# A change to a kernel

A Trainium2 kernel in raw Bass. Each change is traced through the code before it is run; then its result is given, and at the end why.

## The inputs

From the reference program:

~~~python
kernel_name = 'mk_early_fusion_d1_tok_img1024_r4_a6e3a4'
~~~

The reference program's inputs, by name, type and shape:

~~~text
x: float32 [32, 3, 96, 96]
txt: float32 [32, 77, 256]
L0_tok_W: float32 [256, 768]
L0_tok_b: float32 [256]
L0_tok_cls_token: float32 [1, 1, 256]
L0_tok_pos_enc: float32 [1, 37, 256]
L0_attn_Wq: float32 [256, 1024]
L0_attn_Wk: float32 [256, 1024]
L0_attn_Wv: float32 [256, 1024]
L0_attn_Wo: float32 [1024, 256]
L0_ffn_router_w: float32 [256, 8]
L0_ffn_router_b: float32 [8]
L0_ffn_w1: float32 [8, 256, 1024]
L0_ffn_b1: float32 [8, 1024]
L0_ffn_w2: float32 [8, 1024, 256]
L0_ffn_b2: float32 [8, 256]
~~~

## The kernel

This version passes the check below. Parts that the changes do not touch are left out, as marked.

~~~python
from contextlib import ExitStack
import concourse.bass as bass
from concourse import mybir
F32 = mybir.dt.float32
F32R = mybir.dt.float32r
BF16 = mybir.dt.bfloat16
I32 = mybir.dt.int32
ALU = mybir.AluOpType
ACT = mybir.ActivationFunctionType
AX = mybir.AxisListType
B, CH, IMG = 32, 3, 96
PX = 16
NPS = IMG // PX
NP = NPS * NPS
TXT = 77
T = 1 + NP + TXT
D = 256
H, DK = 16, 64
HD = H * DK
E, HID = 8, 1024
TOPK = 2
CAP = -(-B * T * 5 // (4 * E))
EPS = 1e-5
SCALE = DK ** -0.5
NEG = -3.0e38
OUT_OF_RANGE = 16384.0
GB = 4
G = B // GB
GT = GB * T
KC = D // 128
HP = H // 2
PAIRS = HP * GB // 2
PR = CH * PX
HPX = PX // 2
ROW = 272
GATE0, ID = D, D + E
CT = CAP // T
MC = HID // 128
SPLIT_N = (288, CAP - 288)
FIRST_TILES = SPLIT_N[0] // T
SLOT_PARTS = ((0, 3), (3, CT - 3))
XJOBS = [(k, part) for part in SLOT_PARTS for k in range(KC)]
EB = 5
ROUTE_PARTS = (2, 5, 5, 6, 5, 5)
ROUTE_STEPS = sum(ROUTE_PARTS)
CONSTS, SMALL = 9, 64
PIX_ROWS = 16 * CH * GB
TOKENS = 16 * (2 + GB)
assert CAP == CT * T and GT <= 512 and IMG == NPS * PX
def build(nc, x, txt, tokW, tok_b, cls_token, pos_enc, Wq, Wk, Wv, Wo,
          router_w, router_b, w1, b1, w2, b2, out, slots):
    ctx = ExitStack()
    with ctx:
        def sem(name):
            return ctx.enter_context(nc.semaphore(name))
        base_addr = -(-nc.sbuf_base // 32) * 32
        used = [base_addr]
        def place(name, shape, dt=F32):
            size = 2 if dt == BF16 else 4
            for n in shape[1:]:
                size *= n
            t = nc.alloc_sbuf_tensor_at(name, shape, dt, offset=used[0])
            used[0] += -(-size // 32) * 32
            return t
        ident = place("ident", [128, 128])
        b1T = place("b1T", [128, E * MC])
        stage_a = place("stage_a", [128, 2048])
        stage_b = place("stage_b", [128, 2048])
        neg_half = place("neg_half", [T, GB])
        shared = used[0]
        mask = place("mask", [T, T])
        upto = place("upto", [T, T], BF16)
# ... lines 73 to 75 left out
        io8 = place("io8", [T, GB, E])
        wqkv_hi = place("wqkv_hi", [128, KC, 3 * HD], F32R)
        wqkv_lo = place("wqkv_lo", [128, KC, 3 * HD], F32R)
        wo_hi = place("wo_hi", [128, HP, D], F32R)
        wo_lo = place("wo_lo", [128, HP, D], F32R)
        embW = place("embW", [2 * PR, HPX, D])
        pix = place("pix", [2 * PR, GB, NPS, IMG])
        embT = place("embT", [128, KC, GB * NP])
        emb = place("emb", [2 * NP, 2, D])
        base = place("base", [T, D])
        hraw = place("hraw", [T, GB, D])
        xn = place("xn", [T, GB, D])
        hx = place("hx", [T, GB, D])
        h2 = place("h2", [T, GB, D])
        xT_hi = place("xT_hi", [128, KC, GT], F32R)
        xT_lo = place("xT_lo", [128, KC, GT], F32R)
        qT = place("qT", [128, 2, GT])
        kT = place("kT", [128, 2, GB, 2, T])
        vv = place("vv", [T, GB, HD])
        sm = place("sm", [T, 2, 4, T])
        pr = place("pr", [T, 4, 4, T])
        pT = place("pT", [T, 2, 4, T])
        oT_at = used[0]
        oT_hi = place("oT_hi", [128, HP, GT], F32R)
        oT_lo = place("oT_lo", [128, HP, GT], F32R)
        oT_end = used[0]
        x2T = place("x2T", [128, KC, GT])
        rows = place("rows", [T, GB, ROW])
# ... lines 104 to 128 left out
        before = place("before", [T, GB + 1, E], BF16)
# ... lines 130 to 133 left out
        slot = place("slot", [T, TOPK, GB], I32)
        tokid = place("tokid", [T, GB])
        tokid_i = place("tokid_i", [T, GB], I32)
        attention_end = used[0]
        used[0] = oT_at
        tok_raw = place("tok_raw", [128, KC, CH * PX * PX])
        b1_raw = place("b1_raw", [E * MC, 128])
        fill = place("fill", [T, CT, ROW])
# ... lines 142 to 149 left out
        hid_hi = place("hid_hi", [128, MC, CAP], F32R)
        hid_lo = place("hid_lo", [128, MC, CAP], F32R)
        gl = place("gl", [128, 4, SPLIT_N[0]])
        xs = place("xs", [T, CT, ROW])
        xsT_hi = place("xsT_hi", [128, KC, CAP], F32R)
        xsT_lo = place("xsT_lo", [128, KC, CAP], F32R)
        gate = place("gate", [T, CT])
        dest = place("dest", [T, CT], I32)
        ysum = place("ysum", [T, CT, D])
        yout = place("yout", [T, CT, D])
        assert used[0] <= nc.sbuf_usable_end, used[0]
        def psum(name):
            return ctx.enter_context(nc.psum_tensor(name, [128, 512], F32))
        bank = [psum(f"bank{i}") for i in range(3)]
        score_bank = [psum(f"score_bank{i}") for i in range(2)]
        pT_bank = psum("pT_bank")
        o_bank = [psum(f"o_bank{i}") for i in range(2)]
        ident_zero, ident_done = sem("ident_zero"), sem("ident_done")
        mask_zero, consts_done = sem("mask_zero"), sem("consts_done")
        fill_done, base_zero, key_pad = sem("fill_done"), sem("base_zero"), sem("key_pad")
        tokW_in, b1_in, small_in = sem("tokW_in"), sem("b1_in"), sem("small_in")
        stage_a_in, stage_b_in = sem("stage_a_in"), sem("stage_b_in")
        stage_a_hi, stage_b_hi = sem("stage_a_hi"), sem("stage_b_hi")
        stage_a_lo, stage_b_lo = sem("stage_a_lo"), sem("stage_b_lo")
        rows_in, pix_in, tokens_in = sem("rows_in"), sem("pix_in"), sem("tokens_in")
        embedded, embT_done = sem("embedded"), sem("embT_done")
        slots_cleared, out_set = sem("slots_cleared"), sem("out_set")
        filled = sem("filled")
        act_drained, dve_drained = sem("act_drained"), sem("dve_drained")
        scores_done, max_done, bias_done = sem("scores_done"), sem("max_done"), sem("bias_done")
        exp_done, recip_done, normed = sem("exp_done"), sem("recip_done"), sem("normed")
        pT_done, pT_copied = sem("pT_done"), sem("pT_copied")
        o_done, o_hi, o_lo = sem("o_done"), sem("o_hi"), sem("o_lo")
        based, first_based, hx_done = sem("based"), sem("first_based"), sem("hx_done")
        stats1, moments1, vareps1, rstd1_done, xn_done = (sem(n) for n in ("stats1", "moments1", "vareps1", "rstd1_done", "xn_done"))
        stats2, moments2, vareps2, rstd2_done, xn2_done = (sem(n) for n in ("stats2", "moments2", "vareps2", "rstd2_done", "xn2_done"))
        routed, lexp_done = sem("routed"), sem("lexp_done")
        dispatched = sem("dispatched")
        waits_passed = sem("waits_passed")
        b2_in, slots_in, meta_done = sem("b2_in"), sem("slots_in"), sem("meta_done")
        w1_hi_done, w1_lo_done, w2_hi_done, w2_lo_done = (sem(n) for n in ("w1_hi_done", "w1_lo_done", "w2_hi_done", "w2_lo_done"))
        w1_in, w2_in = sem("w1_in"), sem("w2_in")
        e_filled, gelu_done, hid_hi_done, hid_done = (sem(n) for n in ("e_filled", "gelu_done", "hid_hi_done", "hid_done"))
        xs_hi, xs_done, y_done, gated, added = (sem(n) for n in ("xs_hi", "xs_done", "y_done", "gated", "added"))
        block = ctx.enter_context(nc.Block())
        START = ([("W", "a")] * 4 + [("B", "d"), ("E", "d")] + [("X", "ad")] * 2
                 + [("V", "a"), ("V", "d")] * GB + [("Q", "d"), ("K", "ad"), ("Q", "d")])
        AT_E, AT_Y, AT_L, AT_X = 1, 8, 12, 13
        V_FIRST = {AT_X + 1: (0,), AT_X + 2: (1, 2), AT_X + 3: (3,)}
        V_SECOND = {PAIRS + 1: (0, 1), PAIRS + 2: (2, 3)}
# ... lines 200 to 202 left out
        WO_AT, WO_PARTS = 4, 4
        ROUTE_AT = {AT_L + 3: 1, PAIRS: 2, PAIRS + 1: 3, PAIRS + 2: 4}
        LAST_QK = PAIRS - 3
        def next_qk(n):
            return "KQ"[n % 2], n // 2 + 1 + n % 2
# ... lines 208 to 229 left out
        START_JOBS = []
        seen = {}
        for name, by in START:
            START_JOBS.append((name, seen.get(name, 0), by))
            seen[name] = seen.get(name, 0) + 1
        END_JOBS = [("Y", 0, "a"), ("Y", 1, "d"), ("L", 0, "d"), ("C", 0, "d")]
        FIRST, STEADY, LAST = body_jobs(True, False), body_jobs(False, False), body_jobs(False, True)
        def count(jobs, engine=None):
            return sum(1 for j in jobs if engine is None or engine in j[2])
        def before_body(g, engine=None):
            n = count(START_JOBS, engine)
            if isinstance(g, int) and g == 0:
                return n
            n += count(FIRST, engine)
            k = count(STEADY, engine)
            return (g * k) + (n - k)
        def sequence(g):
            if isinstance(g, int) and g == 0:
                return START_JOBS + FIRST, len(START_JOBS)
            own = LAST if isinstance(g, int) and g == G - 1 else STEADY
            prev = START_JOBS + FIRST + STEADY
            return prev + own, len(prev)
        class Jobs:
            def __init__(self, where):
                if isinstance(where, str) and where == "start":
                    self.seq, self.at, self.g = START_JOBS, 0, None
                elif isinstance(where, str):
                    self.seq = START_JOBS + FIRST + STEADY * (G - 2) + LAST + END_JOBS
                    self.at, self.g = len(self.seq) - len(END_JOBS), None
                else:
                    self.seq, self.at = sequence(where)
                    self.g = where
            def index(self, name, k):
                for i in range(self.at, len(self.seq)):
                    if self.seq[i][:2] == (name, k):
                        return i
                raise KeyError((name, k))
            def bank(self, name, k):
                return bank[self.index(name, k) % len(bank)]
            def total(self, i, engine=None):
                own = count(self.seq[self.at:i + 1], engine) if i >= self.at else -count(self.seq[i + 1:self.at], engine)
                if self.g is None:
                    return count(self.seq[:i + 1], engine)
                return before_body(self.g, engine) + own
            def last_before(self, name, k):
                return max(i for i in range(self.at) if self.seq[i][:2] == (name, k))
            def filled(self, name, k):
                return self.total(self.index(name, k))
            def emptied(self, i):
                sems = {"a": act_drained, "d": dve_drained}
                return [(sems[e], self.total(i, e)) for e in self.seq[i][2]]
            def drained(self, name, k):
                return self.emptied(self.index(name, k))
            def bank_free(self, name, k):
                i = self.index(name, k) - len(bank)
                return self.emptied(i) if i >= 0 else []
        NF, NX = 2 * MC, len(XJOBS)
        EJ = NF + NX + CT
        ebanks = bank + o_bank
        def ebank(j):
            return ebanks[j % EB]
        def e_count(e, j, last=False):
            return EJ * e + (NX + j + 1 - (NX if last and j >= NF + NX else 0))
        def pair(g, n):
            return g * PAIRS + n
        def wait_all(eng, waits):
            for s, v in waits:
                eng.wait_ge(s, v)
        def halves(out_ap, a, b, start, stop, pe):
            pe.matmul(out_ap, a[0], b[0], start=start, stop=False)
            pe.matmul(out_ap, a[0], b[1], start=False, stop=False)
            return pe.matmul(out_ap, a[1], b[0], start=False, stop=stop)
        def wait_apart(eng, *waits):
            for s, v in waits:
                eng.wait_ge(s, v)
            if not all(isinstance(v, int) for _, v in waits):
                eng.sem_inc(waits_passed, 1)
        def attention_over(eng):
            eng.wait_ge(dispatched, 16 * TOPK * B)
            eng.wait_ge(out_set, 16 * G)
        @block.sync
        def _(sp):
            def load_pixels(g):
                for c in range(CH):
                    for b in range(GB):
                        src = x[bass.ds(GB * g + b, 1), c].rearrange("b (n r) w -> r (b n) w", r=PX)
                        sp.dma_start(pix[2 * PX * c:2 * PX * (c + 1):2, b, :, :], src).then_inc(rows_in, 16)
                sp.wait_ge(rows_in, PIX_ROWS * (g + 1))
                flat = pix[:, :, :, :].rearrange("p b n w -> p (b n w)")
                sp.dma_start(flat[1:2 * PR:2, 0:GB * NPS * IMG - HPX], flat[0:2 * PR:2, HPX:]).then_inc(pix_in, 16)
            def load_text(g):
                sp.dma_start(hraw[1 + NP:T, :, :], txt[bass.ts(g, GB)].rearrange("b t d -> t b d")).then_inc(tokens_in, 16)
                sp.dma_start(hraw[0:1, :, :], cls_token.broadcast_to([1, GB, D])).then_inc(tokens_in, 16)
            def place_patches():
                for b in range(GB):
                    p0 = (b % 2) * NP
                    sp.dma_start(hraw[1:1 + NP, b, :], emb[p0:p0 + NP, b // 2, :]).then_inc(tokens_in, 16)
            def set_out(g):
                sp.dma_start(out[bass.ts(g, GT), :].rearrange("(b t) d -> t b d", t=T), h2[:, :, :]).then_inc(out_set, 16)
            sp.dma_start(tok_raw[:, :, :], tokW.rearrange("(c p) f -> p c f", p=128)).then_inc(tokW_in, 16)
            load_pixels(0)
            load_text(0)
            sp.dma_start(stage_b[:, :].rearrange("p (c n) -> p c n", c=KC), Wq.rearrange("(c p) n -> p c n", p=128)).then_inc(stage_b_in, 16)
            jobs = Jobs("start")
            wait_all(sp, jobs.drained("E", 0))
            place_patches()
            load_pixels(1)
            sp.wait_ge(fill_done, 2)
            for e in range(E):
                sp.dma_start(slots[e * CAP:(e + 1) * CAP, :].rearrange("(t p) r -> p t r", p=T), fill[:, :, :]).then_inc(slots_cleared, 16)
            sp.dma_start(out[B * T:B * T + CAP, :].rearrange("(t p) r -> p t r", p=T), fill[:, :, 0:D]).then_inc(slots_cleared, 16)
            sp.wait_ge(stage_b_lo, 1)
            sp.dma_start(stage_b[:, :].rearrange("p (c n) -> p c n", c=HP), Wo.rearrange("(c p) n -> p c n", p=128)).then_inc(stage_b_in, 16)
            def body(g, first=False, last=False):
                jobs = Jobs(g)
                if not last and not (isinstance(g, int) and g == G - 2):
                    sp.wait_ge(embedded, g + 2)
                    load_pixels(g + 2)
                if not last:
                    sp.wait_ge(hx_done, 2 * g + 2)
                    load_text(g + 1)
# ... lines 351 to 363 left out
            set_out(G - 1)
            sp.wait_ge(stage_a_lo, 2)
            sp.wait_ge(stage_b_lo, 1 + WO_PARTS)
            def load_w1(e):
                sp.dma_start(stage_a[:, :].rearrange("p (c n) -> p c n", c=KC), w1[bass.ds(e, 1)].rearrange("e (c p) n -> p (e c) n", p=128)).then_inc(w1_in, 16)
            def load_w2(e):
                sp.dma_start(stage_b[:, :].rearrange("p (c n) -> p c n", c=MC), w2[bass.ds(e, 1)].rearrange("e (c p) n -> p (e c) n", p=128)).then_inc(w2_in, 16)
            def load_slots(e):
                sp.dma_start(xs[:, :, :], slots[bass.ts(e, CAP), :].rearrange("(t p) r -> p t r", p=T)).then_inc(slots_in, 16)
# ... lines 373 to 379 left out
            def expert(e, last=False):
                sp.wait_ge(meta_done, 2 * e + 2)
                if not last:
                    load_slots(e + 1)
                sp.wait_ge(w2_lo_done, 4 * e + 4)
                if not last:
                    load_w2(e + 1)
                if not last and not (isinstance(e, int) and e == E - 2):
                    sp.wait_ge(w1_lo_done, 4 * e + 8)
                    load_w1(e + 2)
# ... lines 390 to 395 left out
        def _(pool):
            def after(*waits):
                wait_apart(pool, *waits)
# ... lines 399 to 411 left out
            pool.memset(neg_half[:, :], -0.5).then_inc(consts_done, 1)
            pool.memset(rows[:, :, :], 0.0).then_inc(consts_done, 1)
            pool.memset(before[:, 0, :], 0.0).then_inc(consts_done, 1)
            pool.wait_ge(mask_zero, 2)
# ... lines 416 to 423 left out
            pool.wait_ge(small_in, SMALL)
            pool.tensor_tensor(base[0:1 + NP, :], base[0:1 + NP, :], brow[0:1 + NP, :], ALU.add).then_inc(consts_done, 1)
            def add_base(g, half):
                if half == 0:
                    after((tokens_in, TOKENS * (g + 1)), (consts_done, CONSTS))
                b = slice(2 * half, 2 * half + 2)
                pool.tensor_tensor(hraw[:, b, :], hraw[:, b, :], base[:, None, :].broadcast_to([T, 2, D]), ALU.add).then_inc(based, 1)
            def rstd(k, moments, vareps, done, mv, ve, out_t):
                after((moments, k + 1))
                pool.tensor_scalar(ve[:, :], mv[:, :, 1], EPS, 1.0, ALU.add, ALU.mult).then_inc(vareps, 1)
                after((vareps, k + 1))
                pool.tensor_tensor(out_t[:, :], ve[:, :], neg_half[:, :], ALU.pow).then_inc(done, 1)
            def dispatch(k, i):
                after((routed, ROUTE_STEPS * (k + 1)), (slots_cleared, 16 * (E + 1)))
                b, j = divmod(i, TOPK)
                pool.indirect_dma_start(slots, bass.IndirectOffsetOnAxis(ap=slot[:, j, b:b + 1], axis=0),
                                        rows[:, b, :], None, bounds_check=E * CAP - 1, oob_is_err=False).then_inc(dispatched, 16)
            add_base(0, 0)
            rstd(0, moments1, vareps1, rstd1_done, mv1, ve1, rstd1)
            def body(g, first=False, last=False):
                for n in range(PAIRS + 1):
# ... lines 445 to 450 left out
                    if n in (0, 1):
# ... lines 452 to 456 left out
                        b = slice(2 * n, 2 * n + 2)
                        pool.tensor_tensor(hx[:, b, :], hraw[:, b, :], xn[:, b, :], ALU.add).then_inc(hx_done, 1)
                    if n == AT_RSTD2 and not first:
                        rstd(g - 1, moments2, vareps2, rstd2_done, mv2, ve2, rstd2)
# ... lines 461 to 474 left out
            def w2_low(e):
                stage = stage_b[:, :].rearrange("p (c n) -> p c n", c=MC)
                for k in range(4):
                    c = slice(2 * k, 2 * k + 2)
                    after((w2_hi_done, 4 * e + k + 1))
                    pool.tensor_tensor(w2_lo[:, c, :], stage[:, c, :], w2_hi[:, c, :].bitcast(F32), ALU.subtract).then_inc(w2_lo_done, 1)
            def add_results(e):
                for t in range(CT):
                    after((y_done, CT * e + t + 1))
                    if t == 0:
                        if isinstance(e, int) and e == 0:
                            after((slots_cleared, 16 * (E + 1)))
                        else:
                            after((added, 16 * CT * e))
                    pool.tensor_scalar(yout[:, t, :], ysum[:, t, :], gate[:, t:t + 1], 1.0, ALU.mult, ALU.mult).then_inc(gated, 1)
                    after((gated, CT * e + t + 1))
                    pool.indirect_dma_start(out, bass.IndirectOffsetOnAxis(ap=dest[:, t:t + 1], axis=0),
                                            yout[:, t, :], None, compute_op=ALU.add).then_inc(added, 16)
            attention_over(pool)
            w2_low(0)
# ... lines 495 to 499 left out
        def _(act):
            act.dma_start(b1_raw[:, :], b1.rearrange("e (m p) -> (e m) p", p=128)).then_inc(b1_in, 16)
            def drain(jobs, name, k, dst, src, **kw):
                act.wait_ge(filled, jobs.filled(name, k))
                act.activation(dst, src, ACT.Copy, **kw).then_inc(act_drained, 1)
            def drain_x(jobs, k):
                drain(jobs, "X", k, xT_hi[:, k, :], jobs.bank("X", k)[:, 0:GT])
            def drain_k(jobs, c):
                drain(jobs, "K", c, kT[0:DK, c % 2, :, 0, :], jobs.bank("K", c)[0:DK, 0:GT].rearrange("p (b t) -> p b t", b=GB))
            def drain_v(jobs, b):
                drain(jobs, "V", 2 * b, vv[:, b, 0:512], jobs.bank("V", 2 * b)[0:T, :])
            def drain_y(jobs):
                drain(jobs, "Y", 0, x2T[:, 0, :], jobs.bank("Y", 0)[:, 0:GT])
            jobs = Jobs("start")
            for k in range(4):
                drain(jobs, "W", k, embW[:, 2 * k:2 * k + 2, :], jobs.bank("W", k)[0:2 * PR, :].rearrange("p (j d) -> p j d", j=2))
            act.dma_start(stage_a[:, :].rearrange("p (c n) -> p c n", c=KC), Wv.rearrange("(c p) n -> p c n", p=128)).then_inc(stage_a_in, 16)
            act.dma_start(router_sb[:, :, :], router_w.rearrange("(c p) e -> p c e", p=128)).then_inc(small_in, 16)
            act.dma_start(router_bb[:, :, :], router_b.rearrange("(o b e) -> o b e", o=1, b=1).broadcast_to([T, GB, E])).then_inc(small_in, 16)
            act.wait_ge(base_zero, 2)
            act.dma_start(base[0:1 + NP, :], pos_enc[0, :, :]).then_inc(small_in, 16)
            act.dma_start(brow[1:1 + NP, :], tok_b.rearrange("(o d) -> o d", o=1).broadcast_to([NP, D])).then_inc(small_in, 16)
            act.wait_ge(stage_a_in, 16)
            act.activation(wqkv_hi[:, :, 2 * HD:], stage_a[:, :].rearrange("p (c n) -> p c n", c=KC), ACT.Copy).then_inc(stage_a_hi, 1)
            act.wait_ge(stage_b_in, 16)
            act.activation(wqkv_hi[:, :, 0:HD], stage_b[:, :].rearrange("p (c n) -> p c n", c=KC), ACT.Copy).then_inc(stage_b_hi, 1)
            act.wait_ge(stage_a_lo, 1)
            act.dma_start(stage_a[:, :].rearrange("p (c n) -> p c n", c=KC), Wk.rearrange("(c p) n -> p c n", p=128)).then_inc(stage_a_in, 16)
            act.wait_ge(stage_a_in, 32)
            act.activation(wqkv_hi[:, :, HD:2 * HD], stage_a[:, :].rearrange("p (c n) -> p c n", c=KC), ACT.Copy).then_inc(stage_a_hi, 1)
            for k in range(KC):
                drain_x(jobs, k)
# ... lines 532 to 535 left out
            def router_exp(k):
                act.wait_ge(routed, ROUTE_STEPS * k + ROUTE_PARTS[0])
                act.activation(ex[:, :, :], ls[:, :, :], ACT.Exp).then_inc(lexp_done, 1)
# ... lines 539 to 585 left out
            def split_w1(k):
                c = slice(k % 2 * 512, k % 2 * 512 + 512)
                act.activation(w1_hi[:, k // 2, c], stage_a[:, :].rearrange("p (c n) -> p c n", c=KC)[:, k // 2, c], ACT.Copy).then_inc(w1_hi_done, 1)
            def split_w2(e, k):
                if k == 0:
                    act.wait_ge(w2_in, 16 * e + 16)
                    if not (isinstance(e, int) and e == 0):
                        act.wait_ge(e_filled, e_count(e, -1))
                c = slice(2 * k, 2 * k + 2)
                act.activation(w2_hi[:, c, :], stage_b[:, :].rearrange("p (c n) -> p c n", c=MC)[:, c, :], ACT.Copy).then_inc(w2_hi_done, 1)
            def drain_slots(e, first=False):
                for i, (k, (t0, nt)) in enumerate(XJOBS):
                    j = NF + i
                    act.wait_ge(e_filled, i + 1 if first else e_count(e - 1, j))
                    act.activation(xsT_hi[:, k, t0 * T:(t0 + nt) * T], ebank(j)[:, 0:nt * T], ACT.Copy).then_inc(xs_hi, 1)
            def first_layer(e, first=False):
                for j in range(NF):
                    i, m = divmod(j, MC)
                    if j in (1, 3, 5, 7):
                        split_w2(e, j // 2)
                    waits = [(e_filled, e_count(e, j))]
                    if not (first and j < 4):
                        waits.append((hid_done, NF * e + (j - 3)))
                    wait_apart(act, *waits)
                    act.activation(gl[:, j % 4, 0:SPLIT_N[i]], ebank(j)[:, 0:SPLIT_N[i]], ACT.Gelu,
                                   bias=b1T[:, bass.ds(MC * e + m, 1)]).then_inc(gelu_done, 1)
            def next_w1(e):
                act.wait_ge(w1_in, 16 * (e + 2))
                for k in range(4):
                    split_w1(k)
# ... lines 616 to 620 left out
            def expert(e, first=False, last=False):
                first_layer(e, first)
                if not last:
                    drain_slots(e + 1)
                    next_w1(e)
# ... lines 626 to 630 left out
        def _(dve):
            def split_low(lo, whole, hi, done):
                dve.tensor_tensor(lo, whole, hi.bitcast(F32), ALU.subtract).then_inc(done, 1)
            def drain(jobs, name, k, dst, src):
                dve.wait_ge(filled, jobs.filled(name, k))
                dve.tensor_copy(dst, src).then_inc(dve_drained, 1)
            def drain_x(jobs, k):
                dve.wait_ge(filled, jobs.filled("X", k))
                dve.wait_ge(act_drained, jobs.total(jobs.index("X", k), "a"))
                split_low(xT_lo[:, k, :], jobs.bank("X", k)[:, 0:GT], xT_hi[:, k, :], dve_drained)
            def drain_q(jobs, c):
                drain(jobs, "Q", c, qT[:, c % 2, :], jobs.bank("Q", c)[:, 0:GT])
            def drain_k(jobs, c):
                drain(jobs, "K", c, kT[DK:128, c % 2, :, 1, :], jobs.bank("K", c)[DK:128, 0:GT].rearrange("p (b t) -> p b t", b=GB))
            def drain_v(jobs, b):
                drain(jobs, "V", 2 * b + 1, vv[:, b, 512:1024], jobs.bank("V", 2 * b + 1)[0:T, :])
            def drain_o(jobs, g, k):
                dve.wait_ge(filled, jobs.filled("O", k))
                if not (isinstance(g, int) and g == 0):
                    dve.wait_ge(out_set, 16 * g)
                dve.tensor_tensor(h2[:, 2 * k:2 * k + 2, :], jobs.bank("O", k)[0:T, :].rearrange("p (b d) -> p b d", b=2),
                                  hx[:, 2 * k:2 * k + 2, :], ALU.add).then_inc(dve_drained, 1)
            def statistics(b, src, st, stats):
                dve.bn_stats(st[:, b, :], src[:, b, :]).then_inc(stats, 1)
            def moments(k, st, mv, stats, done):
                wait_apart(dve, (stats, GB * k + GB))
                for b in range(GB):
                    i = dve.bn_aggr(mv[:, b, :], st[:, b, :])
                i.then_inc(done, 1)
            def normalise(b, dst, src, mv, rstd, done):
                dve.tensor_scalar(dst, src, mv[:, b, 0:1], rstd[:, b:b + 1], ALU.subtract, ALU.mult).then_inc(done, 1)
            def drain_embedded(g):
                dve.wait_ge(embedded, g + 1)
                dve.tensor_copy(embT[:, :, :], score_bank[0][:, 0:KC * GB * NP].rearrange("p (k t) -> p k t", k=KC)).then_inc(embT_done, 1)
            def drain_e(jobs):
                drain(jobs, "E", 0, emb[:, :, :], jobs.bank("E", 0)[0:2 * NP, :].rearrange("p (k d) -> p k d", k=2))
            dve.memset(kT[:, :, :, :, :], 0.0).then_inc(key_pad, 1)
            jobs = Jobs("start")
            drain(jobs, "B", 0, b1T[:, :], jobs.bank("B", 0)[:, 0:E * MC])
            dve.wait_ge(stage_a_hi, 1)
            split_low(wqkv_lo[:, :, 2 * HD:], stage_a[:, :].rearrange("p (c n) -> p c n", c=KC), wqkv_hi[:, :, 2 * HD:], stage_a_lo)
            dve.wait_ge(stage_b_hi, 1)
            split_low(wqkv_lo[:, :, 0:HD], stage_b[:, :].rearrange("p (c n) -> p c n", c=KC), wqkv_hi[:, :, 0:HD], stage_b_lo)
            drain_embedded(0)
            drain_e(jobs)
            dve.wait_ge(stage_a_hi, 2)
            split_low(wqkv_lo[:, :, HD:2 * HD], stage_a[:, :].rearrange("p (c n) -> p c n", c=KC), wqkv_hi[:, :, HD:2 * HD], stage_a_lo)
            dve.wait_ge(tokens_in, TOKENS)
            dve.wait_ge(consts_done, CONSTS)
            dve.tensor_tensor(hraw[:, 2:GB, :], hraw[:, 2:GB, :], base[:, None, :].broadcast_to([T, 2, D]), ALU.add).then_inc(first_based, 1)
            dve.wait_ge(first_based, 1)
            for b in (2, 3):
                statistics(b, hraw, st1, stats1)
            dve.wait_ge(based, 1)
            for b in (0, 1):
                statistics(b, hraw, st1, stats1)
            moments(0, st1, mv1, stats1, moments1)
            dve.wait_ge(rstd1_done, 1)
            for b in range(GB):
                normalise(b, xn[:, b, :], hraw[:, b, :], mv1, rstd1, xn_done)
            for k in range(KC):
                drain_x(jobs, k)
            for b in range(GB):
                drain_v(jobs, b)
            drain_embedded(1)
            drain_q(jobs, 0)
            dve.wait_ge(key_pad, 1)
            drain_k(jobs, 0)
            drain_q(jobs, 1)
            dve.wait_ge(consts_done, CONSTS)
            def over_experts(ap):
                return ap[:, :, None].broadcast_to([T, GB, E])
            def route(jobs, k, part):
                at = [ROUTE_STEPS * k + sum(ROUTE_PARTS[:part])]
                made = [0]
                def step(ins):
                    ins.then_inc(routed, 1)
                    made[0] += 1
                def latest():
                    dve.wait_ge(routed, at[0] + made[0])
                if part == 0:
                    dve.wait_ge(filled, jobs.filled("L", 0))
                    dve.tensor_tensor(lg[:, :, :], jobs.bank("L", 0)[0:T, 0:GB * E].rearrange("p (b e) -> p b e", e=E),
                                      router_bb[:, :, :], ALU.add).then_inc(dve_drained, 1)
                    dve.wait_ge(dve_drained, jobs.drained("L", 0)[0][1])
                    step(dve.tensor_reduce(lmax[:, :], lg[:, :, :], AX.X, ALU.max))
                    latest()
                    step(dve.tensor_tensor(ls[:, :, :], lg[:, :, :], over_experts(lmax), ALU.subtract))
                if part == 1:
                    dve.wait_ge(lexp_done, k + 1)
                    step(dve.tensor_reduce(es[:, :], ex[:, :, :], AX.X, ALU.add))
                    latest()
                    step(dve.reciprocal(er[:, :], es[:, :]))
                    latest()
                    step(dve.tensor_tensor(rows[:, :, GATE0:GATE0 + E], ex[:, :, :], over_experts(er), ALU.mult))
                    step(dve.tensor_copy(rows[:, :, ID:ID + 1].rearrange("p b o -> p (b o)"), tokid[:, :]))
                    latest()
                    step(dve.tensor_scalar(tokid[:, :], tokid[:, :], float(GT), None, ALU.add))
                if part in (2, 3):
                    i = part - 2
                    gates = rows[:, :, GATE0:GATE0 + E] if i == 0 else g2[:, :, :]
                    if i == 1:
                        step(dve.scalar_tensor_tensor(out=g2[:, :, :], in0=oh[:, 0], scalar=-2.0, in1=rows[:, :, GATE0:GATE0 + E],
                                                      op0=ALU.mult, op1=ALU.add))
                        latest()
                    step(dve.tensor_reduce(gmax[:, :], gates, AX.X, ALU.max))
                    latest()
                    step(dve.tensor_tensor(eq[:, :, :], gates, over_experts(gmax), ALU.is_equal))
                    latest()
                    step(dve.tensor_tensor(te[:, :, :], eq[:, :, :], io8[:, :, :], ALU.mult))
                    latest()
                    step(dve.tensor_reduce(pick[:, i, :], te[:, :, :], AX.X, ALU.min))
                    latest()
                    step(dve.tensor_tensor(oh[:, i], io8[:, :, :], over_experts(pick[:, i, :]), ALU.is_equal))
                    latest()
                if part == 4:
                    step(dve.tensor_tensor(chosen[:, :, :], oh[:, 0], oh[:, 1], ALU.add))
                    for b in range(GB):
                        latest()
                        step(dve.tensor_tensor(before[:, b + 1, :], before[:, b, :], chosen[:, b, :], ALU.add))
                if part == 5:
                    dve.wait_ge(filled, jobs.filled("C", 0))
                    step(dve.tensor_copy(before[:, 0, :], before[:, GB, :]))
                    dve.tensor_tensor(po_[:, :, :, :], oh[:, :, :, :], jobs.bank("C", 0)[0:T, 0:GB * E].rearrange("p (o b e) -> p o b e", o=1, e=E).broadcast_to([T, TOPK, GB, E]),
                                      ALU.mult).then_inc(dve_drained, 1)
                    dve.wait_ge(dve_drained, jobs.drained("C", 0)[0][1])
                    step(dve.tensor_reduce(ps_[:, :, :], po_[:, :, :, :], AX.X, ALU.add))
                    latest()
                    step(dve.scalar_tensor_tensor(out=sl0[:, :, :], in0=pick[:, :, :], scalar=float(CAP), in1=ps_[:, :, :],
                                                  op0=ALU.mult, op1=ALU.add))
                    step(dve.tensor_scalar(over[:, :, :], ps_[:, :, :], float(CAP), OUT_OF_RANGE, ALU.is_gt, ALU.mult))
                    latest()
                    step(dve.scalar_tensor_tensor(out=slot[:, :, :], in0=sl0[:, :, :], scalar=float(E * CAP - 1), in1=over[:, :, :],
                                                  op0=ALU.add, op1=ALU.add))
                assert made[0] == ROUTE_PARTS[part], (part, made)
            def normalise_rows(k, b):
                dve.wait_ge(rstd2_done, k + 1)
                normalise(b, rows[:, b, 0:D], h2[:, b, :], mv2, rstd2, xn2_done)
            def body(g, first=False, last=False):
                jobs = Jobs(g)
                for n in range(PAIRS + 3):
                    if 1 <= n <= LAST_QK:
                        name, c = next_qk(n - 1)
                        (drain_k if name == "K" else drain_q)(jobs, c)
                    if not last and n == AT_E + 1:
                        drain_e(jobs)
                    if not first and n == AT_Y + 1:
                        drain(jobs, "Y", 1, x2T[:, 1, :], jobs.bank("Y", 1)[:, 0:GT])
                    if not first and n == AT_L + 1:
                        route(jobs, g - 1, 0)
# ... lines 781 to 783 left out
                    if n < PAIRS:
# ... lines 785 to 789 left out
                        dve.wait_ge(max_done, pair(g, n + 1))
                        dve.tensor_scalar(nb[:, n % 2, :], mx[:, n % 2, :], -SCALE, None, ALU.mult).then_inc(bias_done, 1)
                    if 1 <= n <= PAIRS:
                        dve.wait_ge(exp_done, pair(g, n))
# ... lines 794 to 854 left out
            def w1_low(e):
                for k in range(4):
                    c = slice(k % 2 * 512, k % 2 * 512 + 512)
                    dve.wait_ge(w1_hi_done, 4 * e + k + 1)
                    split_low(w1_lo[:, k // 2, c], stage_a[:, :].rearrange("p (c n) -> p c n", c=KC)[:, k // 2, c], w1_hi[:, k // 2, c], w1_lo_done)
            def drain_slots(e):
                for i, (k, (t0, nt)) in enumerate(XJOBS):
                    dve.wait_ge(xs_hi, NX * e + i + 1)
                    split_low(xsT_lo[:, k, t0 * T:(t0 + nt) * T], ebank(NF + i)[:, 0:nt * T],
                              xsT_hi[:, k, t0 * T:(t0 + nt) * T], xs_done)
            def first_layer(e, first=False):
                for j in range(NF):
                    i, m = divmod(j, MC)
                    s, w = SPLIT_N[0] * i, SPLIT_N[i]
                    if j == 6:
                        if not first:
                            wait_apart(dve, (added, 16 * CT * e))
                        dve.tensor_copy(gate[:, :], xs[:, :, bass.ds(GATE0 + e, 1)].rearrange("p t o -> p (t o)")).then_inc(meta_done, 1)
                        dve.tensor_copy(dest[:, :], xs[:, :, ID:ID + 1].rearrange("p t o -> p (t o)")).then_inc(meta_done, 1)
                    dve.wait_ge(gelu_done, NF * e + j + 1)
                    dve.tensor_copy(hid_hi[:, m, s:s + w], gl[:, j % 4, 0:w]).then_inc(hid_hi_done, 1)
                    dve.wait_ge(hid_hi_done, NF * e + j + 1)
                    split_low(hid_lo[:, m, s:s + w], gl[:, j % 4, 0:w], hid_hi[:, m, s:s + w], hid_done)
            def second_layer(e, last=False):
                for t in range(CT):
                    j = NF + NX + t
                    dve.wait_ge(e_filled, e_count(e, j, last))
                    dve.tensor_tensor(ysum[:, t, :], ebank(j)[0:T, 0:D],
                                      b2b[:, bass.ds(e, 1), :].rearrange("p o d -> p (o d)"), ALU.add).then_inc(y_done, 1)
            def expert(e, first=False, last=False):
                first_layer(e, first)
                if not last:
                    drain_slots(e + 1)
                    w1_low(e + 1)
                second_layer(e, last)
            attention_over(dve)
            w1_low(0)
            drain_slots(0)
            dve.wait_ge(b2_in, 16)
            dve.wait_ge(slots_in, 16)
            expert(0, first=True)
            with dve.Fori(1, E - 1) as e:
                expert(e)
            expert(E - 1, last=True)
        @block.tensor
        def _(pe):
            def claim(jobs, name, k):
                wait_all(pe, jobs.bank_free(name, k))
                return jobs.bank(name, k)
            def embed(g):
                pe.wait_ge(pix_in, 16 * (g + 1))
                if not (isinstance(g, int) and g < 2):
                    pe.wait_ge(max_done, pair(g - 1, 0))
                elif g == 1:
                    pe.wait_ge(embT_done, 1)
                tokens = pix[:, :, :, :].rearrange("p b n w -> p (b n w)").rearrange("p (t j) -> p t j", j=PX)
                for k in range(KC):
                    for j in range(HPX):
                        m = pe.matmul(score_bank[0][:, k * GB * NP:(k + 1) * GB * NP], embW[:, j, k * 128:(k + 1) * 128], tokens[:, :, j],
                                      start=(j == 0), stop=(j == HPX - 1))
                m.then_inc(embedded, 1)
            def transpose_patches(jobs, g):
                pe.wait_ge(embT_done, g + 1)
                dst = claim(jobs, "E", 0)
                for i in range(2):
                    for k in range(KC):
                        o = i * D + k * 128
                        m = pe.transpose(dst[0:2 * NP, o:o + 128], embT[:, k, i * 2 * NP:(i + 1) * 2 * NP], ident[:, :])
                m.then_inc(filled, 1)
            def transpose_tokens(jobs, name, src, k):
                dst = claim(jobs, name, k)
                for b in range(GB):
                    m = pe.transpose(dst[:, b * T:(b + 1) * T], src[:, b, k * 128:(k + 1) * 128], ident[0:T, 0:T])
                m.then_inc(filled, 1)
            def project(jobs, name, c):
                dst = claim(jobs, name, c)[:, 0:GT]
                col = (0 if name == "Q" else HD) + c * 128
                for k in range(KC):
                    m = halves(dst, (wqkv_hi[:, k, col:col + 128], wqkv_lo[:, k, col:col + 128]),
                               (xT_hi[:, k, :], xT_lo[:, k, :]), k == 0, k == KC - 1, pe)
                m.then_inc(filled, 1)
            def project_v(jobs, i):
                b, half = divmod(i, 2)
                if i == 0:
                    wait_all(pe, jobs.drained("X", KC - 1))
                    dst = jobs.bank("V", i)[0:T, :]
                else:
                    dst = claim(jobs, "V", i)[0:T, :]
                col = 2 * HD + half * 512
                for k in range(KC):
                    m = halves(dst, (xT_hi[:, k, b * T:(b + 1) * T], xT_lo[:, k, b * T:(b + 1) * T]),
                               (wqkv_hi[:, k, col:col + 512], wqkv_lo[:, k, col:col + 512]), k == 0, k == KC - 1, pe)
                m.then_inc(filled, 1)
            def project_o(jobs, i):
                dst = claim(jobs, "O", i)
                for b in (2 * i, 2 * i + 1):
                    for c in range(HP):
                        m = halves(dst[0:T, (b % 2) * D:(b % 2 + 1) * D],
                                   (oT_hi[:, c, b * T:(b + 1) * T], oT_lo[:, c, b * T:(b + 1) * T]),
                                   (wo_hi[:, c, :], wo_lo[:, c, :]), c == 0, c == HP - 1, pe)
                m.then_inc(filled, 1)
# ... lines 956 to 972 left out
            for k in range(KC):
                pe.wait_ge(xn_done, GB)
                transpose_tokens(jobs, "X", xn, k)
            pe.wait_ge(stage_a_lo, 1)
            for i in range(2 * GB):
                project_v(jobs, i)
            embed(1)
            pe.wait_ge(stage_b_lo, 1)
            project(jobs, "Q", 0)
            pe.wait_ge(stage_a_lo, 2)
            project(jobs, "K", 0)
            project(jobs, "Q", 1)
# ... lines 985 to 987 left out
            def scores(g, n, jobs, first):
                c, b0 = n // 2, 2 * (n % 2)
                if b0 == 0:
                    wait_all(pe, jobs.emptied(jobs.last_before("K", 0) if c == 0 else jobs.index("K", c)))
                if n == 0 and not (isinstance(g, int) and g == G - 1):
                    pe.wait_ge(embT_done, g + 2)
                elif not (first and n < 2):
                    pe.wait_ge(max_done, pair(g, n - 1))
                for b in range(2):
                    m = pe.matmul(score_bank[n % 2][0:T, b * 2 * T:(b + 1) * 2 * T], qT[:, c % 2, (b0 + b) * T:(b0 + b + 1) * T],
                                  kT[:, c % 2, b0 + b, :, :], start=True, stop=True)
                m.then_inc(scores_done, 1)
            def transpose_probs(g, n, first):
                pe.wait_ge(normed, pair(g, n + 1))
                if not (first and n < 1):
                    pe.wait_ge(pT_copied, pair(g, n))
                for i in range(4):
                    m = pe.transpose(pT_bank[0:T, i * T:(i + 1) * T], pr[:, n % 4, i, :], ident[0:T, 0:T])
                m.then_inc(pT_done, 1)
            def weigh_values(g, n, first):
                c, b0 = n // 2, 2 * (n % 2)
                pe.wait_ge(pT_copied, pair(g, n + 1))
                if not (first and n < 2):
                    pe.wait_ge(o_lo, pair(g, n - 1))
                for b in range(2):
                    for h in range(2):
                        v0 = (2 * c + h) * DK
                        m = pe.matmul(o_bank[n % 2][h * DK:(h + 1) * DK, b * T:(b + 1) * T], vv[:, b0 + b, v0:v0 + DK], pT[:, n % 2, 2 * b + h, :],
                                      start=True, stop=True)
                m.then_inc(o_done, 1)
            def logits(jobs):
                if jobs.index("Y", 1) + len(bank) > jobs.index("L", 0):
                    wait_all(pe, jobs.drained("Y", 0) + jobs.drained("Y", 1))
                    dst = jobs.bank("L", 0)
                else:
                    dst = claim(jobs, "L", 0)
                for b in range(GB):
                    for c in range(KC):
                        m = pe.matmul(dst[0:T, b * E:(b + 1) * E], x2T[:, c, b * T:(b + 1) * T], router_sb[:, c, :], start=(c == 0), stop=(c == KC - 1))
                m.then_inc(filled, 1)
            def count_places(jobs, k):
                pe.wait_ge(routed, ROUTE_STEPS * k + sum(ROUTE_PARTS[:5]))
                dst = claim(jobs, "C", 0)[0:T, 0:GB * E]
                pe.matmul(dst, upto[:, :], chosen[:, :, :], start=True, stop=False)
                pe.matmul(dst, ones[:, :], before[:, 0:GB, :], start=False, stop=True).then_inc(filled, 1)
# ... lines 1033 to 1101 left out
            def transpose_slots(e, first=False):
                pe.wait_ge(slots_in, 16 * (e + 1))
                for i, (k, (t0, nt)) in enumerate(XJOBS):
                    if not first:
                        wait_bank(e - 1, NF + i)
                    for t in range(nt):
                        m = pe.transpose(ebank(NF + i)[:, t * T:(t + 1) * T], xs[:, t0 + t, k * 128:(k + 1) * 128], ident[0:T, 0:T])
                    m.then_inc(e_filled, 1)
            def first_layer(e, first=False):
                wait_apart(pe, (w1_lo_done, 4 * (e + 1)))
                for j in range(NF):
                    if j in (0, MC):
                        xs_wait = NX * e + (KC if j == 0 else NX)
                        if j == 0 or first:
                            pe.wait_ge(xs_done, xs_wait)
# ... lines 1117 to 1123 left out
            def second_layer(e, last=False):
                wait_apart(pe, (w2_lo_done, 4 * (e + 1)))
                for t in range(CT):
                    j = NF + NX + t
                    if t in (0, FIRST_TILES):
                        pe.wait_ge(hid_done, NF * e + (MC if t == 0 else NF))
                    wait_bank(e, j, last=last)
                    for m_ in range(MC):
                        m = halves(ebank(j)[0:T, 0:D], (hid_hi[:, m_, t * T:(t + 1) * T], hid_lo[:, m_, t * T:(t + 1) * T]),
                                   (w2_hi[:, m_, :], w2_lo[:, m_, :]), m_ == 0, m_ == MC - 1, pe)
                    m.then_inc(e_filled, 1)
            def expert(e, first=False, last=False):
                first_layer(e, first)
                if not last:
                    transpose_slots(e + 1)
                second_layer(e, last)
# ... lines 1140 to 1144 left out
_INS = ["x", "txt", "L0_tok_W", "L0_tok_b", "L0_tok_cls_token", "L0_tok_pos_enc", "L0_attn_Wq", "L0_attn_Wk",
        "L0_attn_Wv", "L0_attn_Wo", "L0_ffn_router_w", "L0_ffn_router_b", "L0_ffn_w1", "L0_ffn_b1", "L0_ffn_w2",
        "L0_ffn_b2"]
def kernel(**inputs):
# ... lines 1149 to 1153 left out
    for name in _INS:
        a = np.ascontiguousarray(inputs[name])
        arrays[f"in_{name}_dram"] = a
        args.append(nc.dram_tensor(f"in_{name}_dram", a.shape, mybir.dt.from_np(a.dtype), kind="ExternalInput").ap())
    out = nc.dram_tensor("out_dram", (B * T + CAP, D), F32, kind="ExternalOutput").ap()
    slots = nc.dram_tensor("slots_dram", (E * CAP, ROW), F32).ap()
# ... lines 1160 to 1163 left out
~~~

## The check

Each version is built for the chip and then run in the instruction-level simulator with its race detector on. The run must end, and the outputs must be finite and agree with the reference within bounds. A version can fail by a data race, a semaphore race, a deadlock, NaN or inf, wrong values, a read of memory that it has not written, or a refusal by the build. The simulator fills memory that was never written with NaN and refuses most reads of bytes that still belong to an earlier tile.

## Change 1, to the kernel above

~~~diff
--- before.py
+++ after.py
@@ -44,8 +44,8 @@
 ROUTE_PARTS = (2, 5, 5, 6, 5, 5)
 ROUTE_STEPS = sum(ROUTE_PARTS)
 CONSTS, SMALL = 9, 64
-PIX_ROWS = 16 * CH * GB
-TOKENS = 16 * (2 + GB)
+PIX_ROWS = 16 * CH * GB // 2
+TOKENS = 16 * 4
 assert CAP == CT * T and GT <= 512 and IMG == NPS * PX
 def build(nc, x, txt, tokW, tok_b, cls_token, pos_enc, Wq, Wk, Wv, Wo,
           router_w, router_b, w1, b1, w2, b2, out, slots):
@@ -171,7 +171,8 @@
         stage_a_in, stage_b_in = sem("stage_a_in"), sem("stage_b_in")
         stage_a_hi, stage_b_hi = sem("stage_a_hi"), sem("stage_b_hi")
         stage_a_lo, stage_b_lo = sem("stage_a_lo"), sem("stage_b_lo")
-        rows_in, pix_in, tokens_in = sem("rows_in"), sem("pix_in"), sem("tokens_in")
+        rows_in = [sem(f"rows_in{i}") for i in range(2)]
+        pix_in, tokens_in = sem("pix_in"), sem("tokens_in")
         embedded, embT_done = sem("embedded"), sem("embT_done")
         slots_cleared, out_set = sem("slots_cleared"), sem("out_set")
         filled = sem("filled")
@@ -310,20 +311,23 @@
         @block.sync
         def _(sp):
             def load_pixels(g):
-                for c in range(CH):
-                    for b in range(GB):
+                for b in range(GB):
+                    for c in range(CH):
                         src = x[bass.ds(GB * g + b, 1), c].rearrange("b (n r) w -> r (b n) w", r=PX)
-                        sp.dma_start(pix[2 * PX * c:2 * PX * (c + 1):2, b, :, :], src).then_inc(rows_in, 16)
-                sp.wait_ge(rows_in, PIX_ROWS * (g + 1))
+                        sp.dma_start(pix[2 * PX * c:2 * PX * (c + 1):2, b, :, :], src).then_inc(rows_in[b // 2], 16)
                 flat = pix[:, :, :, :].rearrange("p b n w -> p (b n w)")
-                sp.dma_start(flat[1:2 * PR:2, 0:GB * NPS * IMG - HPX], flat[0:2 * PR:2, HPX:]).then_inc(pix_in, 16)
+                half = GB // 2 * NPS * IMG
+                for i in range(2):
+                    sp.wait_ge(rows_in[i], PIX_ROWS * (g + 1))
+                    end = (i + 1) * half - HPX
+                    start = 0 if i == 0 else half - HPX
+                    sp.dma_start(flat[1:2 * PR:2, start:end], flat[0:2 * PR:2, start + HPX:end + HPX]).then_inc(pix_in, 16)
             def load_text(g):
                 sp.dma_start(hraw[1 + NP:T, :, :], txt[bass.ts(g, GB)].rearrange("b t d -> t b d")).then_inc(tokens_in, 16)
                 sp.dma_start(hraw[0:1, :, :], cls_token.broadcast_to([1, GB, D])).then_inc(tokens_in, 16)
             def place_patches():
-                for b in range(GB):
-                    p0 = (b % 2) * NP
-                    sp.dma_start(hraw[1:1 + NP, b, :], emb[p0:p0 + NP, b // 2, :]).then_inc(tokens_in, 16)
+                for q in range(2):
+                    sp.dma_start(hraw[1:1 + NP, q:GB:2, :], emb[q * NP:(q + 1) * NP, :, :]).then_inc(tokens_in, 16)
             def set_out(g):
                 sp.dma_start(out[bass.ts(g, GT), :].rearrange("(b t) d -> t b d", t=T), h2[:, :, :]).then_inc(out_set, 16)
             sp.dma_start(tok_raw[:, :, :], tokW.rearrange("(c p) f -> p c f", p=128)).then_inc(tokW_in, 16)
@@ -669,12 +673,10 @@
             drain(jobs, "B", 0, b1T[:, :], jobs.bank("B", 0)[:, 0:E * MC])
             dve.wait_ge(stage_a_hi, 1)
             split_low(wqkv_lo[:, :, 2 * HD:], stage_a[:, :].rearrange("p (c n) -> p c n", c=KC), wqkv_hi[:, :, 2 * HD:], stage_a_lo)
+            drain_embedded(0)
+            drain_e(jobs)
             dve.wait_ge(stage_b_hi, 1)
             split_low(wqkv_lo[:, :, 0:HD], stage_b[:, :].rearrange("p (c n) -> p c n", c=KC), wqkv_hi[:, :, 0:HD], stage_b_lo)
-            drain_embedded(0)
-            drain_e(jobs)
-            dve.wait_ge(stage_a_hi, 2)
-            split_low(wqkv_lo[:, :, HD:2 * HD], stage_a[:, :].rearrange("p (c n) -> p c n", c=KC), wqkv_hi[:, :, HD:2 * HD], stage_a_lo)
             dve.wait_ge(tokens_in, TOKENS)
             dve.wait_ge(consts_done, CONSTS)
             dve.tensor_tensor(hraw[:, 2:GB, :], hraw[:, 2:GB, :], base[:, None, :].broadcast_to([T, 2, D]), ALU.add).then_inc(first_based, 1)
@@ -690,6 +692,8 @@
                 normalise(b, xn[:, b, :], hraw[:, b, :], mv1, rstd1, xn_done)
             for k in range(KC):
                 drain_x(jobs, k)
+            dve.wait_ge(stage_a_hi, 2)
+            split_low(wqkv_lo[:, :, HD:2 * HD], stage_a[:, :].rearrange("p (c n) -> p c n", c=KC), wqkv_hi[:, :, HD:2 * HD], stage_a_lo)
             for b in range(GB):
                 drain_v(jobs, b)
             drain_embedded(1)
@@ -717,15 +721,16 @@
                     latest()
                     step(dve.tensor_tensor(ls[:, :, :], lg[:, :, :], over_experts(lmax), ALU.subtract))
                 if part == 1:
+                    step(dve.tensor_copy(rows[:, :, ID:ID + 1].rearrange("p b o -> p (b o)"), tokid[:, :]))
+                    latest()
+                    step(dve.tensor_scalar(tokid[:, :], tokid[:, :], float(GT), None, ALU.add))
                     dve.wait_ge(lexp_done, k + 1)
                     step(dve.tensor_reduce(es[:, :], ex[:, :, :], AX.X, ALU.add))
                     latest()
                     step(dve.reciprocal(er[:, :], es[:, :]))
                     latest()
                     step(dve.tensor_tensor(rows[:, :, GATE0:GATE0 + E], ex[:, :, :], over_experts(er), ALU.mult))
-                    step(dve.tensor_copy(rows[:, :, ID:ID + 1].rearrange("p b o -> p (b o)"), tokid[:, :]))
                     latest()
-                    step(dve.tensor_scalar(tokid[:, :], tokid[:, :], float(GT), None, ALU.add))
                 if part in (2, 3):
                     i = part - 2
                     gates = rows[:, :, GATE0:GATE0 + E] if i == 0 else g2[:, :, :]
@@ -902,7 +907,7 @@
                 wait_all(pe, jobs.bank_free(name, k))
                 return jobs.bank(name, k)
             def embed(g):
-                pe.wait_ge(pix_in, 16 * (g + 1))
+                pe.wait_ge(pix_in, 32 * (g + 1))
                 if not (isinstance(g, int) and g < 2):
                     pe.wait_ge(max_done, pair(g - 1, 0))
                 elif g == 1:
~~~

### Trace

1. The hunks in order.
- `PIX_ROWS` goes from 192 to 16*3*4//2 = 96, and `TOKENS` from 96 to 64.
- `rows_in` becomes two semaphores.
- `load_pixels` makes b the outer loop, picks `rows_in[b // 2]`, and splits the shift DMA on `pix` into two, each adding 16 to `pix_in`.
- `place_patches` uses two DMAs instead of four, from `emb` to `hraw`.
- In the DVE start, `drain_embedded(0)` and `drain_e` move ahead of the Wq split, and the Wk split moves behind `drain_x`.
- `route` part 1 does the `rows` ID copy and the `tokid` add before the `lexp_done` wait, and ends with `latest()`.
- `embed` waits for `pix_in` at 32*(g+1).

2. Do the row counts match? For each g, b = 0,1 with c = 0..2 gives six DMAs on `rows_in[0]`, 96 in all; b = 2,3 gives 96 on `rows_in[1]`. The waits are 96, then 192, and 768 at g = 7. Each wait asks for the sum of every increment issued so far, so partial completions of several DMAs cannot meet it early. The next group's rows are issued only after both waits have passed on SP.

3. Do the shift ranges cover the same bytes? NPS = 6 and IMG = 96, so half = 2*6*96 = 1152 and the row is 2304.
- For i = 0, destination 0:1144 comes from source 8:1152.
- For i = 1, destination 1144:2296 comes from source 1152:2304.

The sizes are 1144 and 1152 on both sides, and together they equal the old 0:2296. The first source stays within b = 0,1, whose rows `rows_in[0]` guards. The second lies wholly in b = 2,3. The rows of b = 2,3 may still be landing during the first shift, but they write even partitions from column 1152 up, while the shift reads even partitions below 1152 and writes odd ones. The sets are disjoint.

4. Can `embed` read an unwritten tail? Odd partitions hold 0:2296. The largest column read is 16*143+7 = 2295, so no.

5. Can `pix_in` be met by the wrong increments? Group 0 adds 32, and `embed(0)` waits for 32. `load_pixels(1)` follows SP's wait on `jobs.drained("E", 0)`, which needs the E transpose, `embT_done` 1, `embedded` 1 and so `pix_in` 32. For later groups, `sp.wait_ge(embedded, g + 2)` precedes `load_pixels(g + 2)`. Two DMAs share the semaphore, which the Trainium skill's DMA page warns about for intermediate values, but every wait is for the complete total. The same chain shows that the old shift has finished reading before new rows overwrite `pix`.

6. Does `place_patches` map correctly? The old code sent `emb[(b%2)*36.., b//2]` to `hraw` b. The new q = 0 sends both k planes to b = 0,2, and q = 1 sends them to b = 1,3. Since b = q + 2k, the mapping is identical. The shapes are [36, 2, 256] on both sides, with partition as dim 0. Partitions 1..36 do not meet the text at 37..113 or the class row at 0. Tokens per group are 2 + 2 DMAs = 64. The group 0 waits in DVE and `add_base` both use `TOKENS`. Group g+1's text follows `hx_done` 2g+2, after those waits.

7. Does moving `drain_embedded(0)` forward create a cycle? It needs `embed(0)`, which needs the four ACT W drains (first in ACT's list) and the SP pixel loads. ACT later blocks on `stage_a_lo` 1, and the Wv split that supplies it is still earlier on DVE. The Wq split's `stage_b_hi` needs `stage_b_in` 16 from a DMA that SP issues before it first waits on E. SP's wait on `stage_b_lo` 1 comes after `place_patches`, so DVE is not held by it. Lines 956 to 972 of the PE start are left out. No printed line makes `embed(0)` depend on the Wq split.

8. Who relied on the splits being earlier?
- Wq columns are read by `project(jobs, "Q", 0)` after `stage_b_lo` 1.
- Wo overwrites `stage_b` after the same wait, which also covers ACT's read through `stage_b_hi`.
- Wk columns are read by `project(jobs, "K", 0)` after `stage_a_lo` 2.

The Wv product reads columns 2*HD onward, disjoint from the Wk split's writes at HD:2*HD.

9. Does the later Wk split stall anything? ACT adds `stage_a_hi` 2 before its own `drain_x`, and DVE's `drain_x` waits for those ACT drains, so `stage_a_hi` 2 has been reached by then. PE fills V banks meanwhile and stops for free banks until DVE reaches `drain_v`; PE does not ask for `stage_a_lo` 2 until all V jobs are filled. No cycle forms. The order of `dve_drained` increments stays B, E, X, X, V, matching `START`.

10. `embT` and `emb`: `drain_embedded(1)` still follows `drain_e`, whose `filled` wait covers the PE transposes that read `embT`. Moving the pair as a block keeps this.

11. `route` part 1 counts from 2 after part 0. Copy makes 3, and `latest()` waits for 3 before `tokid` is overwritten, closing that write-after-read. The add makes 4, `es` 5 with a wait, `er` 6 with a wait, and the gates 7 with a wait. `made` is 5, equal to `ROUTE_PARTS[1]`. Part 2 then reads the gates from `rows`; the trailing `latest()` at 7 supplies the read-after-write wait. For later k the base is 28k+2 and the steps are the same.

12. Could the extra early increment confuse `router_exp`, which waits for 28k+2? The `ls` subtraction makes 2, and the copy that follows is a later instruction in DVE's strict FIFO queue. The Trainium skill's PSUM page says engine-attached updates fire on completion. The printed kernel also uses partial waits on consecutive DVE increments, as `xs_done` at NX*e + KC, so the meaning of the count is unchanged.

13. Does the ID write now race the previous group's `dispatch` DMA reading `rows`? The removed protection would be `lexp_done`, which stems from ACT's wait on `routed`. The DVE wait on `dispatched` inside `body` is left out. `normalise_rows` writes `rows[:, b, 0:D]` on DVE for all b. The logits of the same k need x2T, made by the Y jobs at `AT_Y` = 8 from normalised rows, and part 0 waits for `filled` of L. So the rows were already rewritten before part 0, and whatever guards that write precedes the ID copy. PE's row transposes touch columns 0:256, while ID is 264.

14. For k = 0, `tokid` and `rows` come from Pool constants, and DVE waits for `consts_done` at `CONSTS` before the body.

15. Weighing: no fault follows from the printed lines. The riskiest new access is the first shift DMA beside the landing rows of b = 2,3; `sp.wait_ge(rows_in[i], PIX_ROWS * (g + 1))` with source end 1152 closes it. The early ID copy ranks next, with a small residue in left-out body lines. The forecast is that this version passes.

Verdict before the run: it passes the check (chance of passing: 92 in 100).

### Result

The version passed the check.

## Why change 1 passed

A near version failed with a semaphore race:

~~~text
SemaphoreRace: SP (I-154) waits for semaphore $116 rows_in >= 96, which can be met by SP (I-141) (incremented it to 16), SP (I-142) (incremented it to 32), SP (I-143) (incremented it to 48), SP (I-144) (incremented it to 64), SP (I-145) (incremented it to 80), SP (I-146) (incremented it to 96) and also by SP (I-147) (incremented it to 112), SP (I-148) (incremented it to 128), SP (I-149) (incremented it to 144), SP (I-150) (incremented it to 160), SP (I-151) (incremented it to 176), SP (I-152) (incremented it to 192): on hardware the wait may pass after either.
~~~

From that version to this one (the hunks that bear on the fault; 3 others are left out):

~~~diff
--- before.py
+++ after.py
@@ -45,5 +45,5 @@
 ROUTE_STEPS = sum(ROUTE_PARTS)
 CONSTS, SMALL = 9, 64
-PIX_ROWS = 16 * CH * GB
+PIX_ROWS = 16 * CH * GB // 2
 TOKENS = 16 * 4
 assert CAP == CT * T and GT <= 512 and IMG == NPS * PX
@@ -172,5 +172,6 @@
         stage_a_hi, stage_b_hi = sem("stage_a_hi"), sem("stage_b_hi")
         stage_a_lo, stage_b_lo = sem("stage_a_lo"), sem("stage_b_lo")
-        rows_in, pix_in, tokens_in = sem("rows_in"), sem("pix_in"), sem("tokens_in")
+        rows_in = [sem(f"rows_in{i}") for i in range(2)]
+        pix_in, tokens_in = sem("pix_in"), sem("tokens_in")
         embedded, embT_done = sem("embedded"), sem("embT_done")
         slots_cleared, out_set = sem("slots_cleared"), sem("out_set")
@@ -314,9 +315,9 @@
                     for c in range(CH):
                         src = x[bass.ds(GB * g + b, 1), c].rearrange("b (n r) w -> r (b n) w", r=PX)
-                        sp.dma_start(pix[2 * PX * c:2 * PX * (c + 1):2, b, :, :], src).then_inc(rows_in, 16)
+                        sp.dma_start(pix[2 * PX * c:2 * PX * (c + 1):2, b, :, :], src).then_inc(rows_in[b // 2], 16)
                 flat = pix[:, :, :, :].rearrange("p b n w -> p (b n w)")
                 half = GB // 2 * NPS * IMG
                 for i in range(2):
-                    sp.wait_ge(rows_in, PIX_ROWS * g + PIX_ROWS // 2 * (i + 1))
+                    sp.wait_ge(rows_in[i], PIX_ROWS * (g + 1))
                     end = (i + 1) * half - HPX
                     start = 0 if i == 0 else half - HPX
~~~

The easiest place to break was the first shift DMA. It copies `pix` columns 8:1152 as soon as the rows of b = 0 and 1 have landed, while six more row DMAs may be in flight. `rows_in[b // 2]` with `sp.wait_ge(rows_in[i], PIX_ROWS * (g + 1))` keeps it right. Each semaphore gets 6 × 16 = 96 per group, so every wait asks for all that was issued on it.

The near version put all twelve row DMAs (I-141 to I-152, total 192) on one `rows_in` and waited for `PIX_ROWS * g + PIX_ROWS // 2 * (i + 1)`, which is 96 at g = 0, i = 0. The message says that I-141 to I-146 can meet it, and also I-147 to I-152. The message gives the fault: the wait for 96 can be met by either set of increments, and on hardware it may pass after either. The skill's DMA page agrees: engines finish independently, and DMAs in flight on one semaphore can fill the count before the wanted data lands. On a chip the near version could then shift rows not yet written (not run).

`pix_in` and `tokens_in` are still shared by several DMAs, but are waited for only at full totals, 32 and 64 per group. In `route`, the `latest()` after the `tokid` copy orders the overwrite, and the last one orders the gates.

The trace in hindsight. The forecast was right. Step 2 decided it: it counted 96 per semaphore and noted that each wait takes the sum of everything issued, which is exactly what the near version lacked. Step 3 added the disjoint column ranges. Step 7 leaves the hidden start lines of the tensor engine open, and step 13 rests on left-out lines of `body` for the guard between `dispatch` and the ID copy. The pass settles both for the simulator only, as it does step 12's question of whether the early copy's increment disturbs the wait in `router_exp`. It settles nothing about the chip.

To carry over. When one wait for a batch of DMAs is split into waits for parts of it, check that each part has its own semaphore and that each wait equals everything issued on it so far, or else that every increment a wait does not count is ordered after that wait or after the increments it counts; without that order, a half count on a shared semaphore does not say which DMAs have landed.
